# A change to a kernel

A Trainium2 kernel in raw Bass. Each change is traced through the code before it is run; then its result is given, and at the end why.

## The inputs

From the reference program:

~~~python
kernel_name = 'mk_macaron_d1_jaxref_r8_71a774'
~~~

The reference program's inputs, by name, type and shape:

~~~text
L0_attn_x: float32 [2, 2048, 256]
L0_attn_conv_w: float32 [3, 256, 192]
L0_attn_conv_b: float32 [192]
L0_attn_wq: float32 [64, 8, 64]
L0_attn_bq: float32 [8, 64]
L0_attn_wk: float32 [64, 8, 64]
L0_attn_bk: float32 [8, 64]
L0_attn_wv: float32 [64, 8, 64]
L0_attn_bv: float32 [8, 64]
L0_attn_wo: float32 [8, 64, 64]
L0_attn_bo: float32 [64]
L0_attn_proj_w: float32 [64, 256]
L0_attn_proj_b: float32 [256]
L0_ffn_gate_up_proj: float32 [8, 352, 256]
L0_ffn_down_proj: float32 [8, 256, 176]
L0_ffn_router_w: float32 [8, 256]
~~~

## The kernel

This version passes the check below. Parts that the changes do not touch are left out, as marked.

~~~python
from contextlib import ExitStack
import numpy as np
import concourse.bass as bass
from concourse import mybir
ALU = mybir.AluOpType
ACT = mybir.ActivationFunctionType
AX = mybir.AxisListType
F32 = mybir.dt.float32
F32R = mybir.dt.float32r
BF16 = mybir.dt.bfloat16
I32 = mybir.dt.int32
P = 128
BATCH, SEQ, D = 2, 2048, 256
TOKENS = BATCH * SEQ
TILES = TOKENS // P
DC = D // P
E, TOPK = 8, 2
H = 176
GU = 2 * H
HW = H // 2
HC = ((0, HW), (HW, HW))
EW = DC * GU + 2 * D
SLOT_TILES = (TOPK * TOKENS + E * (P - 1)) // P
SLOT_TILES += SLOT_TILES % 2
TAPS, W = 3, 64
NH, KD = 8, 64
SCALE = float(KD) ** -0.5
# ... lines 28 to 33 stand in the diff
BATCHED = 4
EPS = 1e-5
MAGIC = 12582912.0
RSQRT_SEED = float(0x5F3759DF)
MASKED = -1e9
class Overlay:
    def __init__(self, tensor):
        self.tensor, self.at = tensor, 0
    def take(self, rows, n, width):
        first, self.at = self.at, self.at + n * width
        return self.tensor[0:rows, first:self.at].rearrange("p (n w) -> p n w", w=width)
class Steps:
    def __init__(self, eng, sem, gate=None):
        self.eng, self.sem, self.gate, self.n, self.loop = eng, sem, gate, 0, 0
    def did(self, instruction):
        instruction.then_inc(self.sem, 1)
        self.n += 1
    def wait(self):
        self.eng.wait_ge(self.sem, self.loop + self.n)
        if self.gate:
            self.eng.sem_inc(self.gate, 1)
    def enter(self, var, per_round):
        self.n0, self.per_round = self.n, per_round
        self.loop = var * per_round
    def leave(self, rounds):
        assert self.n == self.n0 + self.per_round, (self.n - self.n0, self.per_round)
        self.n, self.loop = self.n0 + rounds * self.per_round, 0
NEWTON = 1 + 3 * 4
def newton(eng, st, va, g, t):
    st.did(eng.tensor_scalar(g.bitcast(I32), va.bitcast(I32), -0.5, RSQRT_SEED, ALU.mult, ALU.add))
    st.wait()
    for _ in range(3):
        st.did(eng.tensor_tensor(t, g, g, ALU.mult))
        st.wait()
        st.did(eng.tensor_tensor(t, t, va, ALU.mult))
        st.wait()
        st.did(eng.tensor_scalar(t, t, -0.5, 1.5, ALU.mult, ALU.add))
        st.wait()
        st.did(eng.tensor_tensor(g, g, t, ALU.mult))
        st.wait()
def macaron_kernel(nc, x, conv_w, conv_b, wq, wk, wvT, wo, bq, bk, bo, proj_w, proj_b, gupT, dpT, rwT,
                   out, h_dram, y_dram):
    ctx = ExitStack()
    with ctx:
        def sb(name, shape, dt=F32):
            return ctx.enter_context(nc.sbuf_tensor(name, shape, dt))
        def pb(name, banks):
            return ctx.enter_context(nc.psum_tensor(name, [P, 512 * banks], F32))
        def sem(name):
            return ctx.enter_context(nc.semaphore(name))
# ... lines 84 to 87 left out
        rw_sb = sb("rw_sb", [P, DC * E])
        conv_sb = sb("conv_sb", [P, DC, TAPS * 3 * W])
        convb_sb = sb("convb_sb", [P, 1])
        wqk_sb = sb("wqk_sb", [P, NH * KD])
        bqk_sb = sb("bqk_sb", [P, 2, NH // 2])
        wvT_sb = sb("wvT_sb", [KD, NH, W + 1])
        wo_sb = sb("wo_sb", [KD, NH, W])
        wvo_hi = sb("wvo_hi", [P, NH * W], F32R)
        wvo_lo = sb("wvo_lo", [P, NH * W], F32R)
# ... lines 97 to 107 stand in the diff
        ident_bf = sb("ident_bf", [P, P], BF16)
        mask_bf = sb("mask_bf", [P, 4 * P], BF16)
        iota_i = sb("iota_i", [P, P], I32)
        iota_f = sb("iota_f", [P, P])
        part_i = sb("part_i", [P, 1], I32)
        part_f = sb("part_f", [P, 1])
        erank = sb("erank", [P, E])
        zeros = sb("zeros", [P, TILES * E])
        keep = sb("keep", [P, TILES])
        stats = sb("stats", [P, GROUP, 6])
        mv = sb("mv", [P, GROUP, 2])
# ... lines 119 to 125 stand in the diff
        lg2 = in_routing.take(P, TILES, E)
        tmp = in_routing.take(P, TILES, E)
        top = sb("top", [P, TOPK, TILES])
        pick = sb("pick", [P, TOPK, TILES])
        oh = sb("oh", [P, TOPK, TILES, E])
        sel_bf = sb("sel_bf", [P, TILES * E], BF16)
        wts = sb("wts", [P, TOPK, TILES])
        wtmp = sb("wtmp", [P, 2, TILES])
        tot = in_routing.take(P, E, TILES)
        cum = in_routing.take(P, E, TILES)
# ... lines 136 to 146 left out
        pr = sb("pr", [P, 2, NH, P])
# ... lines 148 to 152 left out
        RING = 4
        PAIRS = 4
        stage = sb("stage", [P, 2, RING], I32)
        in_experts = Overlay(shared)
        rows = in_experts.take(P, RING, D)
        rowsT_hi = sb("rowsT_hi", [P, 2, D], F32R)
        rowsT_lo = sb("rowsT_lo", [P, 2, D], F32R)
        gate = in_experts.take(P, 2, H)
        hid = in_experts.take(P, 2, H)
        hidT_hi = sb("hidT_hi", [HW, 2, 2 * P], F32R)
        hidT_lo = sb("hidT_lo", [HW, 2, 2 * P], F32R)
        y_sb = in_experts.take(P, RING, D)
        cstage = sb("cstage", [P, 2, PAIRS * TOPK], I32)
        cslots = cstage[:, :, :].rearrange("p a n -> p (a n)").rearrange("p (q k) -> p q k", k=TOPK)
# ... lines 167 to 173 stand in the diff
        qk = sb("qk", [P, 2, P])
# ... lines 175 to 183 stand in the diff
        moments = sb("moments", [P, 2, 2, 2])
        lnvar = sb("lnvar", [P, 2])
        arstd = sb("arstd", [P, 2])
        at = sb("at", [P, 2])
        shift = sb("shift", [P, 2])
# ... lines 189 to 197 stand in the diff
        phase = sem("phase")
# ... lines 199 to 205 stand in the diff
        high = sem("high")
        low = sem("low")
        first = {n: sem(f"first_{n}") for n in "normed transposed copied stored0 stored1".split()}
        last = {n: sem(f"last_{n}") for n in "g0 g1 g2 g3 combined gate".split()}
        x_in = [sem(f"x_in{g}") for g in range(GROUPS)]
        R = [dict() for _ in range(2)]
        for L in range(2):
            for n in ("picked", "diff", "expd", "counted", "tiles", "lanes", "numbered", "tabled", "table",
                      "gate_pool", "staged", "g0", "g1", "g2", "g3", "rowsT", "rowsT_hi", "rowsT_lo", "gu", "silu",
                      "hid", "hidT", "hidT_hi", "hidT_lo",
# ... lines 216 to 224 stand in the diff
        final = sem("final")
        passed_dve = sem("passed_dve")
        passed_pool = sem("passed_pool")
        ENGINES = 5
        block = ctx.enter_context(nc.Block())
        x_rows = x.rearrange("b s d -> (b s) d").rearrange("(i p) d -> p i d", p=P)
        out_rows = out.rearrange("b s d -> (b s) d").rearrange("(i p) d -> p i d", p=P)
        x_view = x_sb[:, :].rearrange("p (i d) -> p i d", d=D)
        w_view = w_lo[:, :].rearrange("p (e n) -> p e n", n=EW)
        loads = [(w_view[:, :, 0:DC * GU], gupT)]
        loads += [(w_view[0:HW, :, DC * GU + c * D:DC * GU + (c + 1) * D], dpT[o:o + w, :, :])
                  for c, (o, w) in enumerate(HC)]
        loads += [(conv_sb[:, :, :], conv_w), (convb_sb[:, 0:1], conv_b[0:2 * W, :]),
# ... lines 238 to 245 stand in the diff
                cols = bass.ds(e * EW + at, width)
                yield w_lo[0:rows_of, cols], w_hi[0:rows_of, cols], w_lo[0:rows_of, cols].bitcast(F32R)
        def x_tile(t):
            return x_sb[:, bass.ds(t * D, D)]
        def after(eng, sem, n):
            if not isinstance(n, int) or n > 0:
                eng.wait_ge(sem, n)
        FIRST_TURN, LOOP_FROM, LOOP_TO, LAST_TURN = -GATHER, 8, TILES - GATHER, TILES + POST
        FIRST_RSTD = 1 - COMBINE
        UNROLL = 4
        def turns(eng, turn, chain=None, per=0):
            for i in range(FIRST_TURN, LOOP_FROM):
                turn(i, i % UNROLL)
            with eng.Fori(0, (LOOP_TO - LOOP_FROM) // UNROLL) as j:
                if chain:
                    chain.enter(j, UNROLL * per)
                for u in range(UNROLL):
                    turn(LOOP_FROM + UNROLL * j + u, u)
            if chain:
                chain.leave((LOOP_TO - LOOP_FROM) // UNROLL)
            for i in range(LOOP_TO, LAST_TURN):
                turn(i, i % UNROLL)
# ... lines 268 to 278 left out
        def there(b):
            return not isinstance(b, int) or 0 <= b < TILES
# ... lines 281 to 286 left out
        def _(sp):
# ... lines 288 to 294 left out
            def store_first():
                with sp.Fori(0, GROUPS // 2) as j:
                    for k in range(2):
                        sp.wait_ge(first["normed"], GROUP * (2 * j + k + 1))
# ... lines 299 to 302 left out
            def store_second():
                with sp.Fori(0, TILES // 2) as j:
                    for q in range(2):
                        sp.wait_ge(T["routed"], 2 * j + q + 1)
                        sp.dma_start(h_dram[bass.ds((2 * j + q) * P, P), :], hr[:, q, :]
                                     ).then_inc(T[f"stored{q}"], 16)
                for q in range(2):
                    sp.wait_ge(T[f"stored{q}"], 16 * TILES // 2)
            def store_y(L):
                r = R[L]
                for u in range(RING):
                    sp.sem_inc(r[f"st{u}"], 16)
# ... lines 315 to 331 left out
            with sp.Fori(0, TILES // 2) as g:
                sp.wait_ge(final, 2 * (g + 1))
                sp.dma_start(out_rows[:, bass.ds(2 * g, 2), :], x_view[:, bass.ds(2 * g, 2), :]).then_inc(written, 16)
            sp.wait_ge(written, 16 * (TILES // 2))
        @block.gpsimd
        def _(pool):
            made_n = [0]
            def const_step(ins):
                ins.then_inc(made, 1)
                made_n[0] += 1
                pool.wait_ge(made, made_n[0])
# ... lines 343 to 348 left out
            const_step(pool.tensor_copy(ident_bf[:, :], ident[:, :]))
            const_step(pool.memset(mask_bf[:, :], 0.0))
            mask_rows = mask_bf[:, :].rearrange("p (h s) -> p h s", s=P)
            const_step(pool.affine_select(out=mask_rows, in_=mask_rows, compare_op=ALU.is_ge, fill=MASKED,
                                          base=0, pattern=[[0, 4], [-1, P]], channel_multiplier=1))
            const_step(pool.iota(iota_i[:, :], pattern=[[1, P]], base=0, channel_multiplier=0))
            const_step(pool.iota(part_i[:, :], pattern=[[0, 1]], base=0, channel_multiplier=1))
            const_step(pool.memset(zeros[:, :], 0.0))
            const_step(pool.memset(keep[:, :], 1.0))
# ... lines 358 to 364 stand in the diff
            def low_parts(first, last):
                with pool.Fori(first, last) as e:
                    for n, (whole, hi, lo) in enumerate(weight_parts(e)):
                        pool.wait_ge(high, 2 * e + n + 1)
                        pool.tensor_tensor(lo, whole, hi.bitcast(F32), ALU.subtract).then_inc(low, 1)
            def numbers(L):
                r = R[L]
                with pool.Fori(0, TILES // BATCHED // 2) as j:
                    for p in range(2):
                        pool.wait_ge(r["tiles"], 2 * j + p + 1)
                        for k in range(TOPK):
                            ins = pool.tensor_tensor(
# ... lines 377 to 380 left out
            def gather_rows(L):
                r = R[L]
                half = 2 * RING
                with pool.Fori(0, SLOT_TILES // half) as j:
                    for k in range(2):
                        pool.wait_ge(r["rowsT"], (2 * j + k) * RING + 1)
                        ids = tok_i[:, bass.ds((2 * j + k) * RING, RING)]
                        pool.tensor_copy(stage[:, k, :], ids).then_inc(r["staged"], 1)
                        pool.wait_ge(r["staged"], 2 * j + k + 1)
                        for u in range(RING):
                            pool.wait_ge(r["rowsT"], (2 * j + k) * RING + u + 1)
                            pool.sem_inc(r["gate_pool"], 1)
# ... lines 393 to 396 left out
            def gather_pairs(L, z):
                r = R[L]
                with pool.Fori(0, TILES // PAIRS // 2) as j:
                    for half in range(2):
                        first_tile = (2 * j + half) * PAIRS
                        pool.wait_ge(z["combined"], first_tile + 1)
                        pool.tensor_copy(cstage[:, half, :], slot_i[:, bass.ds(first_tile, PAIRS), :]
                                         .rearrange("p i k -> p (i k)")).then_inc(r["staged"], 1)
                        pool.wait_ge(r["staged"], SLOT_TILES // RING + 2 * j + half + 1)
                        for p in range(PAIRS):
                            pool.wait_ge(z["combined"], first_tile + p + 1)
                            pool.sem_inc(z["gate"], 1)
                            for k in range(TOPK):
                                pool.indirect_dma_start(
                                    out=yg[:, p, k, :], out_offset=None, in_=y_dram[:, :],
                                    in_offset=bass.IndirectOffsetOnAxis(
                                        ap=cstage[:, half, p * TOPK + k:p * TOPK + k + 1], axis=0)
                                ).then_inc(z[f"g{p}"], 16)
# ... lines 415 to 426 stand in the diff
                        pool.sem_inc(t["gate"], 1)
                        pool.tensor_copy(cslots[:, q, :], slot_i[:, bass.ds(b, 1), :]
                                         .rearrange("p a k -> p (a k)")).then_inc(t["stage"], 1)
                        pool.wait_ge(t["stage"], b + 1)
                        pool.sem_inc(t["gate"], 1)
                        for k in range(TOPK):
                            pool.indirect_dma_start(
# ... lines 434 to 440 stand in the diff
            numbers(0)
            end_phase(pool, 1)
            gather_rows(0)
            end_phase(pool, 2)
            attention()
            end_phase(pool, 3)
# ... lines 447 to 452 left out
        def _(a):
            def experts(r):
                a.sem_inc(r["rowsT_hi"], 2)
                a.sem_inc(r["hidT_hi"], 2)
                a.sem_inc(r["y_sb"], 2)
                def silu_s(p, s):
                    a.wait_ge(r["gu"], s + 1 + 2)
                    a.wait_ge(r["hid"], s + 1)
                    a.activation(gate[:, p, :], CC[:, 512 * p:512 * p + H], ACT.Silu).then_inc(r["silu"], 1)
                def rows_high(p, s):
                    a.wait_ge(r["rowsT"], s + 1 + RING)
                    a.wait_ge(r["gu"], s + 1)
                    a.activation(rowsT_hi[:, p, :], (A, B)[p][:, 0:D], ACT.Copy).then_inc(r["rowsT_hi"], 1)
                def hid_high(p, s):
                    a.wait_ge(r["hidT"], s + 1 + 2)
                    a.wait_ge(r["y"], s + 1)
                    a.activation(hidT_hi[:, p, :], (F, G)[p][0:HW, 0:2 * P], ACT.Copy).then_inc(r["hidT_hi"], 1)
# ... lines 470 to 486 left out
            def attention():
                t = T
                def turn(i, u):
                    if there(i + COMBINE - 1) or there(i - 3):
                        after(a, t["before"], upto(i + COMBINE))
                        after(a, t["after"], upto(i - 2))
                        a.activation(lnvar[:, :], moments[:, (u - 1) % 2, :, 1], ACT.Ln, bias=eps[:, 0:1]
                                     ).then_inc(a_steps.sem, 1)
                        a_steps.n += 1
                        a_steps.wait()
# ... lines 497 to 503 stand in the diff
                        after(a, t["logits"], b)
                        a.activation(hT_sb[:, 0, :], A[:, D:2 * D], ACT.Copy).then_inc(t["hT"], 1)
                    if there(i + 2):
                        a.wait_ge(t["qk"], i + 3)
                        a.activation(vst_hi[:, u % 2, :], B[:, P:2 * P], ACT.Copy).then_inc(t["vhi"], 1)
                    if there(i + 4):
                        b, q = i + 4, u % 2
                        a.wait_ge(t["rstd"], i - FIRST_RSTD + 1)
                        after(a, t["xT"], b - 1)
                        a.activation(ha[:, q, :], x_tile(b), ACT.Identity, bias=shift[:, 0:1], scale=arstd[:, 0:1]
                                     ).then_inc(t["normed"], 1)
                    if there(i - 3):
                        b, q = i - 3, (u - 3) % 2
                        a.wait_ge(t["rstd"], i - FIRST_RSTD + 1)
                        after(a, t["hrT"], b - 1)
                        after(a, t[f"stored{q}"], 8 * (b - q))
                        a.activation(hr[:, q, :], x_tile(b), ACT.Identity, bias=shift[:, 1:2], scale=arstd[:, 1:2]
                                     ).then_inc(t["routed"], 1)
                    if there(i - 1):
                        a.wait_ge(t["prT"], i)
                        for half, done in enumerate(("prT_even", "prT_odd")):
# ... lines 525 to 530 stand in the diff
                        if there(i - 4):
                            a.wait_ge(t["hrT"], i - 3)
                        after(a, t["halo"], b - 1)
                        a.activation(xT[:, q, :, TAPS - 1:], A[:, 0:D].rearrange("p (c n) -> p c n", c=DC),
                                     ACT.Copy).then_inc(t["xT_sb"], 1)
                    if there(i):
                        a.wait_ge(t["max"], i + 1)
# ... lines 538 to 544 stand in the diff
                a.wait_ge(wprep, 2)
                a.activation(wvo_hi[:, :], A[:, :], ACT.Copy).then_inc(wprep, 1)
                a.activation(wvo_sum[:, :], B[0:W + 1, 0:W], ACT.Copy).then_inc(wprep, 1)
                a.preload_act_table_set("natural_log_exp_and_others")
                a_steps = Steps(a, a_chain)
                turns(a, turn, a_steps, 1)
            def first_copies():
                def copy(p, t):
                    a.wait_ge(first["transposed"], t + 1)
                    a.activation(hT_sb[:, p, :], (A, B)[p][:, 0:D], ACT.Copy).then_inc(first["copied"], 1)
# ... lines 555 to 559 left out
                with a.Fori(0, E) as e:
                    for p in range(2):
                        copy(p, TILES - 2 * E + 2 * e + p)
                    for whole, hi, _ in weight_parts(e):
                        a.activation(hi, whole, ACT.Copy).then_inc(high, 1)
# ... lines 565 to 567 left out
            a.sem_inc(first["copied"], 2)
# ... lines 569 to 581 left out
        def _(v):
# ... lines 583 to 587 left out
            v.tensor_scalar(erank[:, :], iota_f[:, 0:E], -float(E), None, ALU.add).then_inc(const, 1)
# ... lines 589 to 592 left out
            def first_norm():
                for g in range(GROUPS):
# ... lines 595 to 597 left out
                    st.wait()
                    v.sem_inc(passed_dve, 1)
                    for u in range(GROUP):
                        st.did(v.bn_aggr(mv[:, u, :], stats[:, u, :]))
                    st.wait()
                    st.did(v.tensor_scalar(var[:, :], mv[:, :, 1], EPS, None, ALU.add))
                    st.wait()
# ... lines 605 to 607 left out
                    for u in range(GROUP):
                        if g >= 2:
                            v.wait_ge(first["transposed"], GROUP * (g - 2) + u + 1)
                        v.tensor_scalar(h_rings[g % 2][:, u, :], x_tile(GROUP * g + u), mv[:, u, 0:1],
                                        rstd[:, u:u + 1], ALU.subtract, ALU.mult).then_inc(first["normed"], 1)
            def add_experts(z, t, q, rows_in):
                v.wait_ge(z[f"g{q}"], rows_in)
                for k in range(TOPK):
                    st.did(v.scalar_tensor_tensor(out=x_tile(t), in0=yg[:, q, k, :], scalar=wts[:, k, bass.ds(t, 1)],
                                                  in1=x_tile(t), op0=ALU.mult, op1=ALU.add))
                    st.wait()
                v.sem_inc(z["combined"], 1)
            def last_sum():
                v.sem_inc(last["combined"], PAIRS)
                with v.Fori(0, TILES // PAIRS) as j:
                    st.enter(j, PAIRS * TOPK)
                    for q in range(PAIRS):
                        add_experts(last, PAIRS * j + q, q, 16 * TOPK * (j + 1))
                        v.sem_inc(final, 1)
                st.leave(TILES // PAIRS)
            def route(L, from_psum):
                r = R[L]
                def step(i):
                    st.did(i)
                    st.wait()
# ... lines 633 to 648 left out
                v.tensor_tensor(sel_bf[:, :].rearrange("p (i e) -> p i e", e=E), oh[:, 0, :, :], oh[:, 1, :, :],
                                ALU.add).then_inc(r["picked"], 1)
                v.tensor_tensor(wtmp[:, 1, :], top[:, 1, :], top[:, 0, :], ALU.subtract).then_inc(r["diff"], 1)
# ... lines 652 to 679 left out
                with v.Fori(0, TILES // BATCHED // 2) as j:
                    for p in range(2):
                        v.wait_ge(r["tabled"], 2 * j + p + 1)
                        at = bass.ds((2 * j + p) * BATCHED, BATCHED)
                        for where, onehot, width, done in ((stile, tile_oh, SLOT_TILES, "tiles"),
                                                           (slane, lane_oh, P, "lanes")):
                            for k in range(TOPK):
                                ins = v.tensor_tensor(
# ... lines 688 to 703 left out
            def experts(r):
                v.sem_inc(r["hid"], 2)
                v.sem_inc(r["rowsT_lo"], 2)
                v.sem_inc(r["hidT_lo"], 2)
# ... lines 708 to 712 left out
                def rows_low(p, s):
                    v.wait_ge(r["rowsT_hi"], s + 1 + 2)
                    v.tensor_tensor(rowsT_lo[:, p, :], (A, B)[p][:, 0:D], rowsT_hi[:, p, :].bitcast(F32),
                                    ALU.subtract).then_inc(r["rowsT_lo"], 1)
                def hid_low(p, s):
                    v.wait_ge(r["hidT_hi"], s + 1 + 2)
                    v.tensor_tensor(hidT_lo[:, p, :], (F, G)[p][0:HW, 0:2 * P], hidT_hi[:, p, :].bitcast(F32),
                                    ALU.subtract).then_inc(r["hidT_lo"], 1)
# ... lines 721 to 723 left out
                        rows_low((u + 1) % 2, s + 1)
                    if is_tile(s):
                        hid_s(u % 2, s)
                    if is_tile(s - 1):
                        hid_low((u - 1) % 2, s - 1)
                expert_steps(v, step)
# ... lines 730 to 744 stand in the diff
                        v.wait_ge(t["conv"], i + 3)
                        v.tensor_scalar(qk[:, u % 2, :], B[:, 0:P], convb_sb[:, 0:1], None, ALU.add
                                        ).then_inc(t["qk"], 1)
# ... lines 748 to 767 stand in the diff
                                        negate=True).then_inc(t["max"], 1)
# ... lines 769 to 790 stand in the diff
                        v.tensor_copy(lg[:, bass.ds(b, 1), :].rearrange("p a e -> p (a e)"), B[:, LG_AT:LG_AT + E]
                                      ).then_inc(t["lg"], 1)
                    if there(i + 1):
                        v.wait_ge(t["qkh"], i + 2)
# ... lines 795 to 817 stand in the diff
            route(0, True)
            end_phase(v, 1)
            experts(R[0])
            end_phase(v, 2)
            attention()
            end_phase(v, 3)
# ... lines 824 to 829 left out
        def _(pe):
            held_regs = [pe.alloc_register(f"weights_held{u}") for u in range(2)]
            next_regs = [pe.alloc_register(f"weights_next{u}") for u in range(RING)]
            def weights_vo():
                for h in range(NH):
                    for half in range(2):
                        i = pe.matmul(A[W * half:W * (half + 1), h * W:(h + 1) * W], wvT_sb[:, h, 0:W], wo_sb[:, h, :],
                                      start=True, stop=True)
                i.then_inc(wprep, 1)
                for h in range(NH):
                    i = pe.matmul(B[0:W + 1, 0:W], wvT_sb[:, h, :], wo_sb[:, h, :], start=(h == 0), stop=(h == NH - 1))
                i.then_inc(wprep, 1)
# ... lines 842 to 848 stand in the diff
                def turn(u, t):
                    pe.wait_ge(z["normed"], t + 1)
                    pe.wait_ge(z["copied"], t + 1)
                    for c in range(DC):
                        i = pe.transpose((A, B)[u % 2][:, c * P:(c + 1) * P],
                                         h_rings[u // GROUP][:, u % GROUP, c * P:(c + 1) * P], ident[:, :])
                    i.then_inc(z["transposed"], 1)
                def logits(p, t):
                    pe.wait_ge(z["copied"], t + 3)
                    for c in range(DC):
# ... lines 859 to 869 left out
            def route(L):
# ... lines 871 to 873 left out
                pe.matmul(B[:, 0:TILES * E], ones_bf[:, :], sel_bf[:, :], start=True, stop=True).then_inc(r["counted"], 1)
                pe.matmul(G[:, 0:SLOT_TILES], zeros[:, 0:P], zeros[:, 0:SLOT_TILES], start=True, stop=False,
                          skip_group_check=True)
                pe.sem_inc(r["tabled"], 2)
# ... lines 878 to 886 left out
                pe.matmul(G[:, 0:SLOT_TILES], zeros[:, 0:P], zeros[:, 0:SLOT_TILES], start=False, stop=True,
                          skip_group_check=True).then_inc(r["table"], 1)
            def experts(r):
                pe.sem_inc(r["rowsT"], RING)
                pe.sem_inc(r["gu"], 2)
                pe.sem_inc(r["hidT"], 2)
                pe.sem_inc(r["y"], 2)
# ... lines 894 to 904 left out
                def gate_up(u, s, e):
# ... lines 906 to 908 left out
                    for c in range(DC):
                        at = bass.ds(e + c * GU, GU)
# ... lines 911 to 923 left out
                def down(u, s, e):
# ... lines 925 to 927 left out
                    at = [bass.ds(e + DC * GU + c * D, D) for c in range(2)]
# ... lines 929 to 949 left out
                at = [held(reg) for reg in held_regs]
                for s in range(2):
                    step(s, s, 0, at[s], None)
                with pe.Fori(0, ROUNDS) as j:
                    at = [held(reg) for reg in held_regs + next_regs]
# ... lines 955 to 960 left out
                at = [held(reg) for reg in held_regs + next_regs]
# ... lines 962 to 964 left out
            def attention():
                t = T
                def turn(i, u):
                    if there(i + 2):
                        b, q = i + 2, u % 2
                        pe.wait_ge(t["xT_sb"], b + 1)
# ... lines 971 to 973 left out
                        pe.sem_inc(passed_pe, 1)
                        for k in range(TAPS):
                            for c in range(DC):
                                pe.matmul(B[W * c:W * (c + 1), P:2 * P], conv_sb[:, c, V_AT + k * W:V_AT + (k + 1) * W],
                                          xT[:, q, c, k:k + P], start=(k == 0), stop=(k == TAPS - 1),
                                          skip_group_check=True)
                        for c in range(DC):
                            for k in range(TAPS):
                                x = pe.matmul(B[:, 0:P], conv_sb[:, c, k * P:(k + 1) * P], xT[:, q, c, k:k + P],
                                              start=(c == 0 and k == 0), stop=(c == DC - 1 and k == TAPS - 1))
                        x.then_inc(t["conv"], 1)
                    if there(i):
                        pe.wait_ge(t["qkh_sb"], i + 1)
                        after(pe, t["exp"], i)
                        for half in range(2):
                            pe.matmul(SS[:, 512 * half:512 * (half + 1)], ident_bf[:, :], mask_bf[:, :],
                                      start=True, stop=False, skip_group_check=True)
                        for h in range(NH):
                            lo, at_h, m = KD * (h % 2), HEAD_AT[h], h // 2
# ... lines 993 to 1000 stand in the diff
                    if there(i + 3):
                        b, q = i + 3, (u + 3) % 2
                        pe.wait_ge(t["normed"], b + 1)
                        after(pe, t["xT_sb"], b)
                        after(pe, t["hT"], i - POST + 1)
                        for c in range(DC):
                            x = pe.transpose(A[:, c * P:(c + 1) * P], ha[:, q, c * P:(c + 1) * P], ident[:, :])
                        x.then_inc(t["xT"], 1)
                    if there(i - 4):
                        b, q = i - 4, u % 2
                        pe.wait_ge(t["routed"], b + 1)
                        after(pe, t["hT"], b)
                        if not there(i + 3):
                            pe.wait_ge(t["xT_sb"], TILES)
                        for c in range(DC):
                            x = pe.transpose(A[:, D + c * P:D + (c + 1) * P], hr[:, q, c * P:(c + 1) * P],
# ... lines 1017 to 1027 stand in the diff
                            pe.wait_ge(t["qkv"], i + 3)
                        after(pe, t["lg"], i - POST)
                        for c in range(DC):
                            x = pe.matmul(B[:, LG_AT:LG_AT + E], hT_sb[:, 0, c * P:(c + 1) * P],
                                          rw_sb[:, c * E:(c + 1) * E], start=(c == 0), stop=(c == DC - 1))
                        x.then_inc(t["logits"], 1)
                    if there(i - 1):
                        pe.wait_ge(t["vo_sb"], i + 1 if there(i) else i)
# ... lines 1036 to 1048 stand in the diff
                        pe.sem_inc(passed_pe, 1)
                        for m in range(4):
                            for n in range(2):
                                x = pe.matmul(CC[:, 512 * n + m * P:512 * n + (m + 1) * P],
# ... lines 1053 to 1059 stand in the diff
                        x.then_inc(t["vo"], 1)
                turns(pe, turn)
            pe.wait_ge(rw_in, 16)
            pe.wait_ge(const, 4)
            first_router()
            pe.wait_ge(loaded, 16 * len(loads))
            end_phase(pe, 0)
# ... lines 1067 to 1115 left out
~~~

## The check

Each version is built for the chip and then run in the instruction-level simulator with its race detector on. The run must end, and the outputs must be finite and agree with the reference within bounds. A version can fail by a data race, a semaphore race, a deadlock, NaN or inf, wrong values, a read of memory that it has not written, or a refusal by the build. The simulator fills memory that was never written with NaN and refuses most reads of bytes that still belong to an earlier tile.

## Change 1, to the kernel above

~~~diff
--- before.py
+++ after.py
@@ -28,6 +28,7 @@
 LG_AT = 3 * P
 V_AT = TAPS * 2 * W
 GATHER, COMBINE, POST = 8, 5, 5
+HEAD_STRIDE = 74
 HEAD_AT = [4 * (h % 2) + h // 2 for h in range(NH)]
 GROUP = 8
 GROUPS = TILES // GROUP
@@ -97,11 +98,8 @@
         bo_sb = sb("bo_sb", [W, 1])
         cbv_sb = sb("cbv_sb", [W + 1, 1])
         wvo_sum = sb("wvo_sum", [W + 1, W])
-        mha_bias = sb("mha_bias", [P, 1])
-        proj_sb = sb("proj_sb", [P, D])
-        projb_sb = sb("projb_sb", [33, D])
-        projb_parts = sb("projb_parts", [33, D], F32R)
-        ones_r = sb("ones_r", [33, P], F32R)
+        mha_bias = sb("mha_bias", [W, 1])
+        proj_sb = sb("proj_sb", [W + 1, D])
         ident = sb("ident", [P, P])
         before_bf = sb("before_bf", [P, P], BF16)
         ones_bf = sb("ones_bf", [P, P], BF16)
@@ -119,7 +117,7 @@
         var = sb("var", [P, GROUP])
         rstd = sb("rstd", [P, GROUP])
         nt = sb("nt", [P, GROUP])
-        shared = sb("shared", [P, 3584])
+        shared = sb("shared", [P, 3600])
         hT_sb = sb("hT_sb", [P, 2, D])
         lg = sb("lg", [P, TILES, E])
         in_routing = Overlay(shared)
@@ -167,7 +165,7 @@
         yg = sb("yg", [P, PAIRS, TOPK, D])
         in_attention = Overlay(shared)
         qkh = in_attention.take(P, NH, P)
-        vo = in_attention.take(P, 2, 512)
+        vo = in_attention.take(P, 2, NH * (W + 1)).rearrange("p q (h w) -> p q h w", w=W + 1)
         prT = in_attention.take(P, NH, P)
         ha = in_attention.take(P, 2, D)
         xT = sb("xT", [P, 2, DC, P + TAPS - 1])
@@ -175,9 +173,10 @@
         vst_hi = sb("vst_hi", [P, 2, P], F32R)
         vst_lo = sb("vst_lo", [P, 2, P], F32R)
         nmax = sb("nmax", [P, 2, NH])
-        psums = sb("psums", [P, 2, NH])
-        prec = sb("prec", [P, 2, NH])
-        mhaT = sb("mhaT", [P, P])
+        prec = sb("prec", [P, NH])
+        heads = sb("heads", [P, NH, W])
+        mha = sb("mha", [P, W])
+        mhaT = sb("mhaT", [W + 1, P])
         hr = sb("hr", [P, 2, D])
         eps = sb("eps", [P, 1])
         astats = sb("astats", [P, 2, 6])
@@ -189,9 +188,11 @@
         A = pb("A", 1)
         B = pb("B", 1)
         CC = pb("CC", 2)
-        F = pb("F", 1)
         SS = pb("SS", 2)
-        G = pb("G", 1)
+        FG = pb("FG", 2)
+        F, G = FG[:, 0:512], FG[:, 512:1024]
+        by_head = FG[:, 0:NH * HEAD_STRIDE].rearrange("p (h w) -> p h w", w=HEAD_STRIDE)
+        mha_ps, out_ps = FG[0:W, 640:768], FG[:, 768:1024]
         loaded = sem("loaded")
         made = sem("made")
         const = sem("const")
@@ -199,7 +200,6 @@
         dve = sem("dve")
         pool_steps = sem("pool_steps")
         wprep = sem("wprep")
-        projb = sem("projb")
         qk_scaled = sem("qk_scaled")
         a_chain = sem("a_chain")
         passed_pe = sem("passed_pe")
@@ -216,9 +216,9 @@
                       "y", "y_sb", "st0", "st1", "st2", "st3"):
                 R[L][n] = sem(f"r{L}_{n}")
         T = {n: sem(f"a_{n}") for n in (
-            "g0", "g1", "g2", "g3", "stage", "gate", "combined", "before", "after", "seed", "rstd", "normed", "xT",
-            "xT_sb", "halo", "conv", "qk", "vhi", "qkv", "qkh", "qkh_sb", "vo", "vo_sb", "scores", "max", "exp", "rec",
-            "norm", "prT", "prT_even", "prT_odd", "mha", "mhaT", "out", "res", "routed", "hrT", "hT", "logits", "lg",
+            "g0", "g1", "g2", "g3", "stage", "gate", "combined", "before", "after", "seed", "vo_ones", "rstd", "normed", "xT",
+            "xT_sb", "halo", "conv", "qk", "vhi", "qkv", "qkh", "qkh_sb", "vo", "vo_sb", "scores", "max", "exp",
+            "prT", "prT_even", "prT_odd", "ctx", "heads", "mha", "mha_ps", "mhaT", "out", "res", "routed", "hrT", "hT", "logits", "lg",
             "stored0", "stored1")}
         written = sem("written")
         rw_in = sem("rw_in")
@@ -238,8 +238,7 @@
                   (cbv_sb[0:W, :], conv_b[2 * W:3 * W, :]), (wqk_sb[0:W, :], wq), (wqk_sb[W:2 * W, :], wk),
                   (bqk_sb[:, 0, :], bq.rearrange("a (m p) -> p (a m)", p=P)),
                   (bqk_sb[:, 1, :], bk.rearrange("a (m p) -> p (a m)", p=P)), (wvT_sb[:, :, :], wvT),
-                  (wo_sb[:, :, :], wo), (bo_sb[:, :], bo), (proj_sb[0:W, :], proj_w), (proj_sb[W:2 * W, :], proj_w),
-                  (projb_sb[0:1, :], proj_b), (projb_sb[32:33, :], proj_b)]
+                  (wo_sb[:, :, :], wo), (bo_sb[:, :], bo), (proj_sb[0:W, :], proj_w), (proj_sb[W:W + 1, :], proj_b)]
         N_CONST = 11 + BATCH + 3
         def weight_parts(e):
             for rows_of, at, width in ((P, 0, DC * GU), (HW, DC * GU, 2 * D)):
@@ -358,7 +357,7 @@
             for b in range(1, BATCH + 1):
                 edge = b * TILES // BATCH - 1
                 const_step(pool.memset(keep[:, edge:edge + 1], 0.0))
-            const_step(pool.memset(mha_bias[:, :], 0.0))
+            const_step(pool.memset(mhaT[W:W + 1, :], 1.0))
             const_step(pool.memset(cbv_sb[W:W + 1, :], 1.0))
             const_step(pool.memset(eps[:, :], EPS))
             assert made_n[0] == N_CONST
@@ -415,12 +414,29 @@
             def attention():
                 t = T
                 def turn(i, u):
-                    if there(i - 1):
-                        q = (u - 1) % 2
-                        pool.wait_ge(t["rec"], i)
-                        pool.tensor_tensor(pr[:, q, :, :], pr[:, q, :, :],
-                                           prec[:, q, :].unsqueeze(2).to_broadcast([P, NH, P]),
-                                           ALU.mult).then_inc(t["norm"], 1)
+                    if there(i + COMBINE - 1) or there(i - 3):
+                        m = moments[:, (u - 1) % 2, :, :]
+                        pool.wait_ge(t["seed"], i - FIRST_RSTD + 1)
+                        pool.sem_inc(passed_pool, 1)
+                        steps.did(pool.tensor_scalar(at[:, :], m[:, :, 1], EPS, -0.5, ALU.add, ALU.mult))
+                        for other in (arstd, arstd):
+                            steps.wait()
+                            steps.did(pool.tensor_tensor(at[:, :], at[:, :], other[:, :], ALU.mult))
+                        steps.wait()
+                        steps.did(pool.tensor_scalar(at[:, :], at[:, :], 1.5, None, ALU.add))
+                        steps.wait()
+                        steps.did(pool.tensor_tensor(arstd[:, :], arstd[:, :], at[:, :], ALU.mult))
+                        steps.did(pool.tensor_scalar(shift[:, :], m[:, :, 0], -1.0, None, ALU.mult))
+                        steps.wait()
+                        pool.tensor_tensor(shift[:, :], shift[:, :], arstd[:, :], ALU.mult).then_inc(t["rstd"], 1)
+                    if there(i + 3):
+                        b, q = i + 3, (u + 3) % 2
+                        pool.wait_ge(t["xT_sb"], b + 1)
+                        after(pool, t["conv"], b)
+                        pool.sem_inc(passed_pool, 1)
+                        pool.tensor_tensor(xT[:, 1 - q, :, 0:TAPS - 1], xT[:, q, :, P:P + TAPS - 1],
+                                           keep[:, bass.ds(b, 1)].unsqueeze(2).to_broadcast([P, DC, TAPS - 1]),
+                                           ALU.mult).then_inc(t["halo"], 1)
                     b, q = i + GATHER, (u + GATHER) % PAIRS
                     if there(b):
                         after(pool, t["combined"], b - PAIRS + 1)
@@ -434,7 +450,9 @@
                                 out=yg[:, q, k, :], out_offset=None, in_=y_dram[:, :],
                                 in_offset=bass.IndirectOffsetOnAxis(ap=cslots[:, q, k:k + 1], axis=0)
                             ).then_inc(t[f"g{q}"], 16)
-                turns(pool, turn)
+                steps = Steps(pool, pool_steps, passed_pool)
+                pool.memset(vo[:, :, :, W:W + 1], 1.0).then_inc(t["vo_ones"], 1)
+                turns(pool, turn, steps, 6)
             low_parts(0, E - 3)
             end_phase(pool, 0)
             low_parts(E - 3, E)
@@ -497,7 +515,8 @@
                         a.activation(arstd[:, :], lnvar[:, :], ACT.Exp, scale=-0.5).then_inc(t["seed"], 1)
                     if there(i):
                         a.wait_ge(t["vo"], i + 1)
-                        a.activation(vo[:, u % 2, :], F[:, :], ACT.Copy).then_inc(t["vo_sb"], 1)
+                        a.activation(vo[:, u % 2, :, 0:W], F.rearrange("p (h w) -> p h w", w=W), ACT.Copy
+                                     ).then_inc(t["vo_sb"], 1)
                     if there(i - POST):
                         b = i - POST
                         a.wait_ge(t["hrT"], b + 1)
@@ -525,6 +544,10 @@
                             a.activation(prT[:, 4 * half:4 * half + 4, :],
                                          CC[:, 512 * half:512 * (half + 1)].rearrange("p (h n) -> p h n", h=4),
                                          ACT.Copy).then_inc(t[done], 1)
+                    if there(i - 2):
+                        a.wait_ge(t["mha_ps"], i - 1)
+                        after(a, t["out"], i - 2)
+                        a.activation(mhaT[0:W, :], mha_ps, ACT.Identity, bias=mha_bias[:, 0:1]).then_inc(t["mhaT"], 1)
                     if there(i + 3):
                         b, q = i + 3, (u + 3) % 2
                         a.wait_ge(t["xT"], b + 1)
@@ -538,7 +561,7 @@
                         after(a, t["prT"], i - 1)
                         for h in range(NH):
                             e = a.activation(pr[:, u % 2, h, :], SS[:, h * P:(h + 1) * P], ACT.Exp,
-                                             bias=nmax[:, u % 2, h:h + 1], accum_out=psums[:, u % 2, h:h + 1])
+                                             bias=nmax[:, u % 2, h:h + 1])
                         e.then_inc(t["exp"], 1)
                 a.activation(wqk_sb[0:W, :], wqk_sb[0:W, :], ACT.Copy, scale=SCALE).then_inc(qk_scaled, 1)
                 a.activation(bqk_sb[:, 0, :], bqk_sb[:, 0, :], ACT.Copy, scale=SCALE).then_inc(qk_scaled, 1)
@@ -730,15 +753,12 @@
             def attention():
                 t = T
                 def turn(i, u):
-                    if there(i - 1):
-                        q = (u - 1) % 2
-                        v.wait_ge(t["exp"], i)
-                        v.reciprocal(prec[:, q, :], psums[:, q, :]).then_inc(t["rec"], 1)
                     if there(i + COMBINE):
                         b, q = i + COMBINE, (u + COMBINE) % PAIRS
                         add_experts(t, b, q, 16 * TOPK // PAIRS * (b - q + PAIRS))
                         st.did(v.bn_stats(astats[:, 0, :], x_tile(b)))
                         st.wait()
+                        after(v, t["rstd"], i - FIRST_RSTD)
                         v.sem_inc(passed_dve, 1)
                         v.bn_aggr(moments[:, u % 2, 0, :], astats[:, 0, :]).then_inc(t["before"], 1)
                     if there(i + 2):
@@ -748,20 +768,6 @@
                         v.wait_ge(t["vhi"], i + 3)
                         v.tensor_tensor(vst_lo[:, u % 2, :], B[:, P:2 * P], vst_hi[:, u % 2, :].bitcast(F32),
                                         ALU.subtract).then_inc(t["qkv"], 1)
-                    if there(i + COMBINE - 1) or there(i - 3):
-                        m = moments[:, (u - 1) % 2, :, :]
-                        v.wait_ge(t["seed"], i - FIRST_RSTD + 1)
-                        st.did(v.scalar_tensor_tensor(out=at[:, :], in0=arstd[:, :], scalar=-0.5, in1=arstd[:, :],
-                                                      op0=ALU.mult, op1=ALU.mult))
-                        st.wait()
-                        st.did(v.scalar_tensor_tensor(out=at[:, :], in0=m[:, :, 1], scalar=EPS, in1=at[:, :],
-                                                      op0=ALU.add, op1=ALU.mult))
-                        st.wait()
-                        st.did(v.scalar_tensor_tensor(out=arstd[:, :], in0=at[:, :], scalar=1.5, in1=arstd[:, :],
-                                                      op0=ALU.add, op1=ALU.mult))
-                        st.wait()
-                        v.scalar_tensor_tensor(out=shift[:, :], in0=m[:, :, 0], scalar=-1.0, in1=arstd[:, :],
-                                               op0=ALU.mult, op1=ALU.mult).then_inc(t["rstd"], 1)
                     if there(i):
                         v.wait_ge(t["scores"], i + 1)
                         v.tensor_reduce(nmax[:, u % 2, :], SS[:, :].rearrange("p (h s) -> p h s", s=P), AX.X, ALU.max,
@@ -769,22 +775,21 @@
                     if there(i - 2):
                         b = i - 2
                         v.wait_ge(t["out"], b + 1)
-                        st.did(v.tensor_tensor(x_tile(b), x_tile(b), G[:, 0:D], ALU.add))
+                        st.did(v.tensor_tensor(x_tile(b), x_tile(b), out_ps, ALU.add))
                         st.wait()
                         v.sem_inc(t["res"], 1)
                         st.did(v.bn_stats(astats[:, 1, :], x_tile(b)))
                         st.wait()
+                        after(v, t["rstd"], i - FIRST_RSTD)
                         v.sem_inc(passed_dve, 1)
                         v.bn_aggr(moments[:, u % 2, 1, :], astats[:, 1, :]).then_inc(t["after"], 1)
                     if there(i - 1):
-                        v.wait_ge(t["mha"], i)
-                        v.tensor_scalar(mhaT[:, :], F[:, 0:P], mha_bias[:, 0:1], None, ALU.add).then_inc(t["mhaT"], 1)
-                    if there(i + 3):
-                        b, q = i + 3, (u + 3) % 2
-                        v.wait_ge(t["xT_sb"], b + 1)
-                        after(v, t["conv"], b)
-                        v.tensor_scalar(xT[:, 1 - q, :, 0:TAPS - 1], xT[:, q, :, P:P + TAPS - 1],
-                                        keep[:, bass.ds(b, 1)], None, ALU.mult).then_inc(t["halo"], 1)
+                        v.wait_ge(t["ctx"], i)
+                        st.did(v.reciprocal(prec[:, :], by_head[:, :, W]))
+                        st.wait()
+                        v.tensor_tensor(heads[:, :, :], by_head[:, :, 0:W],
+                                        prec[:, :].unsqueeze(2).to_broadcast([P, NH, W]), ALU.mult
+                                        ).then_inc(t["heads"], 1)
                     if there(i - POST):
                         b = i - POST
                         v.wait_ge(t["logits"], b + 1)
@@ -795,23 +800,20 @@
                         v.tensor_tensor(qkh[:, :, :], CC[:, :].rearrange("p (m n) -> p m n", n=P),
                                         bqk_sb[:, :, :].rearrange("p a m -> p (a m)").unsqueeze(2)
                                         .to_broadcast([P, NH, P]), ALU.add).then_inc(t["qkh_sb"], 1)
-                v.tensor_copy(ones_r[:, :], ones_bf[0:33, :]).then_inc(projb, 1)
-                st.did(v.tensor_copy(projb_parts[:, :], zeros[0:33, 0:D]))
-                st.wait()
-                v.tensor_copy(projb_parts[0:1, :], projb_sb[0:1, :]).then_inc(projb, 1)
-                st.did(v.tensor_copy(projb_parts[32:33, :], projb_sb[32:33, :]))
-                st.wait()
-                v.tensor_tensor(projb_parts[32:33, :], projb_sb[32:33, :], projb_parts[32:33, :].bitcast(F32),
-                                ALU.subtract).then_inc(projb, 1)
+                    if there(i - 1):
+                        v.wait_ge(t["heads"], i)
+                        after(v, t["mha_ps"], i - 1)
+                        v.tensor_reduce(mha[:, :], heads[:, :, :].rearrange("p h w -> p w h"), AX.X, ALU.add
+                                        ).then_inc(t["mha"], 1)
                 st.did(v.memset(moments[:, :, :, :], 1.0))
                 v.memset(xT[:, 0, :, 0:TAPS - 1], 0.0).then_inc(const, 1)
                 v.wait_ge(wprep, 4)
                 v.tensor_tensor(wvo_lo[:, :], A[:, :], wvo_hi[:, :].bitcast(F32), ALU.subtract).then_inc(wprep, 1)
                 v.wait_ge(wprep, 6)
-                v.tensor_tensor(mha_bias[0:W, :], G[0:W, 0:1], bo_sb[:, :], ALU.add).then_inc(wprep, 1)
+                v.tensor_tensor(mha_bias[:, :], G[0:W, 0:1], bo_sb[:, :], ALU.add).then_inc(wprep, 1)
                 v.wait_ge(wprep, 7)
                 v.wait_ge(qk_scaled, 2)
-                turns(v, turn, st, TOPK + 1 + 3 + 2)
+                turns(v, turn, st, TOPK + 1 + 2 + 1)
             first_norm()
             end_phase(v, 0)
             v.wait_ge(loaded, 16 * len(loads))
@@ -842,7 +844,7 @@
                 pe.wait_ge(wprep, 4)
                 pe.matmul(G[0:W, 0:1], wvo_sum[:, :], cbv_sb[:, :], start=True, stop=True).then_inc(wprep, 1)
                 pe.wait_ge(wprep, 7)
-                pe.wait_ge(projb, 3)
+                pe.wait_ge(T["vo_ones"], 1)
                 pe.wait_ge(qk_scaled, 2)
             def first_router():
                 z = first
@@ -993,8 +995,13 @@
                             x = pe.matmul(SS[:, at_h * P:(at_h + 1) * P], qkh[lo:lo + KD, m, :],
                                           qkh[lo:lo + KD, 4 + m, :], start=False, stop=True, skip_group_check=True)
                         x.then_inc(t["scores"], 1)
+                    if there(i - 2):
+                        after(pe, t["res"], i - 2)
+                        pe.wait_ge(t["mha"], i - 1)
+                        pe.sem_inc(passed_pe, 1)
+                        pe.transpose(mha_ps, mha[:, :], ident[:, :]).then_inc(t["mha_ps"], 1)
                     if there(i - 1):
-                        pe.wait_ge(t["norm"], i)
+                        pe.wait_ge(t["exp"], i)
                         for h in range(NH):
                             x = pe.transpose(CC[:, h * P:(h + 1) * P], pr[:, (u - 1) % 2, h, :], ident[:, :])
                         x.then_inc(t["prT"], 1)
@@ -1017,11 +1024,8 @@
                                              ident[:, :])
                         x.then_inc(t["hrT"], 1)
                     if there(i - 2):
-                        after(pe, t["res"], i - 2)
                         pe.wait_ge(t["mhaT"], i - 1)
-                        pe.matmul(G[:, 0:D], mhaT[:, :], proj_sb[:, :], start=True, stop=False)
-                        pe.matmul(G[:, 0:D], ones_r[:, :], projb_parts[:, :], start=False, stop=True
-                                  ).then_inc(t["out"], 1)
+                        pe.matmul(out_ps, mhaT[:, :], proj_sb[:, :], start=True, stop=True).then_inc(t["out"], 1)
                     if there(i - POST):
                         pe.wait_ge(t["hT"], i - POST + 1)
                         if there(i + 2):
@@ -1036,13 +1040,12 @@
                         pe.wait_ge(t["prT_even"], i)
                         pe.wait_ge(t["prT_odd"], i)
                         pe.sem_inc(passed_pe, 1)
-                        for m in range(NH // 2):
-                            for half in range(2):
-                                h = 2 * m + half
-                                x = pe.matmul(F[W * half:W * (half + 1), 0:P],
-                                              vo[:, (u - 1) % 2, h * W:(h + 1) * W], prT[:, HEAD_AT[h], :],
-                                              start=(m == 0), stop=(m == NH // 2 - 1), skip_group_check=True)
-                        x.then_inc(t["mha"], 1)
+                        for h in range(NH):
+                            if h == NH - 1:
+                                after(pe, t["res"], i - 1)
+                            x = pe.matmul(by_head[:, h, 0:W + 1], prT[:, HEAD_AT[h], :], vo[:, (u - 1) % 2, h, :],
+                                          start=True, stop=True)
+                        x.then_inc(t["ctx"], 1)
                     if there(i + 1):
                         b, q = i + 1, (u + 1) % 2
                         pe.wait_ge(t["qkv"], b + 1)
@@ -1053,7 +1056,7 @@
                                               wqk_sb[W * n:W * (n + 1), m * P:(m + 1) * P], qk[W * n:W * (n + 1), q, :],
                                               start=True, stop=True)
                         x.then_inc(t["qkh"], 1)
-                        after(pe, t["mhaT"], i)
+                        after(pe, t["heads"], i)
                         after(pe, t["vo_sb"], i + 1)
                         for n, (part, weights) in enumerate(((vst_hi, wvo_hi), (vst_hi, wvo_lo), (vst_lo, wvo_hi))):
                             x = pe.matmul(F[:, :], part[:, q, :], weights[:, :], start=(n == 0), stop=(n == 2))
~~~

### Trace

1. Hunks in order.
 - `HEAD_STRIDE = 74` is new.
 - `mha_bias` becomes [64,1] and `proj_sb` [65,256]; `projb_sb`, `projb_parts` and `ones_r` go.
 - `shared` grows to 3600, and `vo` gains a 65th column per head.
 - `psums` goes, `prec` shrinks, `heads` and `mha` arrive, and `mhaT` is [65,128].
 - PSUM F and G become halves of `FG`, with views `by_head`, `mha_ps` and `out_ps`.
 - Semaphores `projb`, `rec`, `norm` go; `vo_ones`, `ctx`, `heads`, `mha_ps` arrive.
 - `loads` and one constant memset change.
 - Pool takes the rstd block and the halo, and loses the normalisation of `pr`.
 - ACT writes `vo` by head, writes `mhaT`, and drops `accum_out`.
 - DVE loses rec, rstd, halo and projb; it gains reciprocal, `heads` and the `mha` reduce.
 - PE gains the `mha` transpose, uses one `out` matmul, and makes 8 `by_head` matmuls.

2. Space. The overlay is 1024+1040+1024+512 = 3600, exactly `shared`. Added per partition: 64+2048+256 = 2368 bytes. Removed: 1024+1024+512+64+32 = 2656. SBUF shrinks. PSUM is 1+1+2+2+2 = 8 banks.

3. Does a head straddle a bank? Head 6 starts at 444 and ends at 509, under 512. Head 7 runs 518 to 583, in bank 1. `mha_ps` is 640:768 and `out_ps` 768:1024, both bank 1. Each matmul stays in one bank, as the Trainium skill's PSUM page requires. All new groups are start-and-stop, so clearing `has_written` harms no partial sum; the three F matmuls run consecutively on PE.

4. Arithmetic. `prT[:, HEAD_AT[h], :]` has keys on partitions, and `vo[..., h, :]` is keys by 65, so `by_head[:, h, 0:64]` is the unnormalised context and column 64 the sum of exponentials. Reciprocal, multiply and sum over h give the former output, since the old `proj_sb` held `proj_w` twice to add even and odd heads. Row 64 of `mhaT` is 1.0 and row 64 of `proj_sb` is `proj_b`. Pool computes (var+EPS)(-0.5)·r·r+1.5, then times r: the same Newton step.

5. Who writes the ones? `pool.memset(vo[:, :, :, W:W+1], 1.0)` follows Pool's phase-2 end, and PE waits `pe.wait_ge(T["vo_ones"], 1)` in its weight preparation, which also waits on `qk_scaled` from ACT's attention. ACT writes only 0:W. The `mhaT` row is a constant step replacing another, so N_CONST holds.

6. Step counts. Pool per turn: 1+2+1+1+1 = 6, matching `turns(pool, turn, steps, 6)`. DVE: 2 adds, 1 bn_stats, 2 in the residual, 1 reciprocal = 6 = TOPK+1+2+1. `pool_steps` starts at count 0; no printed line uses it earlier, and left-out lines cannot be judged. Pool's two unwaited steps (`arstd`, `shift`) are both covered by the next wait.

7. Can DVE overwrite `moments` while Pool reads it? FIRST_RSTD = -4, so rstd after turn i is i+5. Turn i writes slot u%2, last read on turn i-1, whose rstd is i+4. `after(v, t["rstd"], i - FIRST_RSTD)` is i+4. At i=-5 and -4 the value is -1 and 0, skipped. At i=33 it is 37, given by turn 32. The rstd turns are contiguous from -4 to 34. `arstd` goes ACT, seed, Pool, rstd, ACT; `shift` is rewritten only after the next seed, an ACT instruction behind the reads in its strict FIFO.

8. Halo on Pool, i=10: b=13, waits xT_sb 14 and conv 13, so tile 12's conv has read xT[1-q] columns 0:2. ACT rewrites xT[q] after halo b-1, which includes tile b-2's read. All operands are SBUF, which GpSimd may access. `keep` broadcasts a [P,1,1] view; legal as a zero-step read. The conv's waits at lines 971-973 are left out, but its halo producer still increments once per tile.

9. The removed `v.wait_ge(t["exp"], i)`: does `nmax` lose its guard? DVE writes slot u%2 after scores i+1, and PE's scores waited `after(pe, t["exp"], i)`, so exp of tile i-2 is done. SS is protected by the same line. `pr` is overwritten after prT i-1, covering tile i-2; its only other reader, Pool, is gone. Nothing is lost.

10. Bank 1 conflicts, turn i. PE transposes tile i-2 into `mha_ps` after res i-2 (DVE finished `out_ps` of tile i-3) and mha i-1 (so `heads` of tile i-2 was read). ACT reads `mha_ps`; PE's next bank-1 write, `out_ps`, waits mhaT i-1. DVE reads `out_ps`; PE's head 7 waits res i-1 under `if h == NH - 1`. DVE reads head 7; PE's next access there is turn i+1's transpose, behind mha i. ACT's read against DVE: the previous `heads` precedes mha, and the next `out_ps` read follows mhaT. Every cross-engine pair is ordered.

11. Bank 0. `by_head` heads 0 to 6 overwrite F only after `vo_sb` i+1, so ACT has copied tile i. F for tile i+1 waits heads i. At i=32 the F block is absent on turn 31, so is tile 30's DVE read ordered before tile 31's heads? Turn 32's transpose waits mha 31, behind heads of tile 30. It is.

12. SBUF reuse. `mha` is rewritten after mha_ps i-1, so tile i-2 was transposed. `mhaT` is rewritten after out i-2. `heads` is read after `v.wait_ge(t["heads"], i)`; its next write on DVE comes after a reciprocal issued behind that reduce and waited for, on a strict FIFO. `vo`'s slot for tile i was read on PE before vo i+1 was produced.

13. Deadlock, turn i. PE's transpose needs DVE's reduce of turn i-1. ACT's mhaT needs that transpose plus earlier ACT work, among it rstd i+5 (Pool, from ACT's own seed), qk i+3 (DVE, from conv at the head of PE's turn) and prT i (PE, right behind that transpose). PE's `out` needs mhaT; DVE's residual needs out; PE's head 7 needs res; DVE's reciprocal needs ctx; DVE's qkh step needs PE's qkh; DVE's reduce needs mha_ps from the same PE turn, already issued. ACT's xT copy needs PE's xT and hrT transposes, both ahead of the mhaT wait. Pool turn i-1's halo needs ACT's xT_sb and PE's conv of turn i-1 only. First trip i=1: res 0 is skipped. Last, i=33: mha 32 comes from DVE turn 32. No cycle.

14. Legality. `heads` takes one PSUM input and one SBUF broadcast. The transpose is [128,64] to [64,128] with `ident`. The out matmul has K=65. Identity was already in use on ACT. F and G are now access patterns, sliced as `x_view` already is.

15. Weighing. No printed line gives a fault. The riskiest access is head 7 written in the bank of `out_ps`, closed by `after(pe, t["res"], i - 1)`. Residual doubt lies in left-out uses of `pool_steps` and the two-dimension broadcast of `keep`. The version is expected to pass.

Verdict before the run: it passes the check (chance of passing: 80 in 100).

### Result

The version passed the check. It also gave the right result on a Trainium2 chip.

## Why change 1 passed

A near version failed with a data race:

~~~text
RaceCondition: Single-core race (core 0)
WRITE(moments) without proper synchronization with prior op READ(moments) which is Pool instruction #157, but this WRITE is only synchronized with Pool instructions through #151.
Prior Instruction I-571 :  PL TensorScalarPtr out=[dt.float32@at_set:[[2, 128], [1, 2]]] in=[dt.float32@moments_set+5:[[8, 128], [2, 2]], 0.00001, -0.5] op0=AluOpType.add reverse0=False op1=AluOpType.mult reverse1=False apply_transpose=False is_tensor_scalar_addr=False is_scalar_tensor_tensor=False is_tensor_tensor_scan=False negate_second_output=False  update:S[pool_steps]++1
[cut]
~~~

From that version to this one:

~~~diff
--- before.py
+++ after.py
@@ -759,4 +759,5 @@
                         st.did(v.bn_stats(astats[:, 0, :], x_tile(b)))
                         st.wait()
+                        after(v, t["rstd"], i - FIRST_RSTD)
                         v.sem_inc(passed_dve, 1)
                         v.bn_aggr(moments[:, u % 2, 0, :], astats[:, 0, :]).then_inc(t["before"], 1)
@@ -780,4 +781,5 @@
                         st.did(v.bn_stats(astats[:, 1, :], x_tile(b)))
                         st.wait()
+                        after(v, t["rstd"], i - FIRST_RSTD)
                         v.sem_inc(passed_dve, 1)
                         v.bn_aggr(moments[:, u % 2, 1, :], astats[:, 1, :]).then_inc(t["after"], 1)
@@ -997,4 +999,5 @@
                         after(pe, t["res"], i - 2)
                         pe.wait_ge(t["mha"], i - 1)
+                        pe.sem_inc(passed_pe, 1)
                         pe.transpose(mha_ps, mha[:, :], ident[:, :]).then_inc(t["mha_ps"], 1)
                     if there(i - 1):
~~~

The change moves the rstd block from DVE to Pool. In the earlier kernel DVE itself read `moments` and, on the same queue, stepped through `st.wait()` before its next `bn_aggr`. Now Pool reads what DVE overwrites, so a wait must replace that order.

On turn i DVE writes slot `u % 2`, last read by Pool on turn i-1. `rstd` first rises on turn -4, so turn i-1 leaves it at i+4. `after(v, t["rstd"], i - FIRST_RSTD)` waits for exactly i+4, ahead of both `bn_aggr` writes. The increment sits on Pool's last `shift` product, behind the waited reads of `m`.

The near version lacked both of those lines. Its message names a WRITE of `moments` against Pool #157, a `TensorScalarPtr` whose input `moments_set+5` with 0.00001 and -0.5 is `m[:, :, 1]` of slot 1; the write was ordered with Pool only through #151. The message shown does not say which of the two `bn_aggr` writes raced. The printed code points to the first: the second follows `v.wait_ge(t["out"], b + 1)`, and that `out` needs ACT's `mhaT` of turn i, which ACT issues after its own wait for `rstd` i+5. The rule comes from the message and the code: a write must be ordered after another engine's read of the same bytes. The third differing hunk, a `passed_pe` increment, does not touch `moments`.

The trace in hindsight. The forecast was right. Step 7 decided it: it recomputed i+4 and skipped the values -1 and 0, which recount correctly, as do the 6 steps per turn of step 6 and the 2368 and 2656 bytes of step 2. Step 8's "which includes tile b-2's read" holds only for Pool's halo read; the conv's read of that slot is closed by `a.wait_ge(t["qk"], i + 3)`, which the step did not quote. Step 13 never put DVE's new `rstd` wait into its cycle search. Step 15 named head 7 as riskiest, while the near run broke at `moments`. The pass settles, for the checker, the doubts over `pool_steps` in left-out lines and the `keep` broadcast; the chip run gave the right result.

To carry over. When a block that reads a double-buffered tile moves to another engine, find the writer of that tile and check that it now waits for the new reader's count for the slot it is about to overwrite, on the first, a middle and the last trip.
